# A change to a kernel

A Trainium2 kernel in Tile for eight cores. Each change is traced through the code before it is run; then its result is given, and at the end why.

## The inputs

From the reference program:

~~~python
kernel_name = 'mk_vit_tower_d1_tok_img1024_r4_cdf952'
~~~

The reference program's inputs, by name, type and shape, before any split over the cores:

~~~text
x: bfloat16 [16, 3, 256, 256]
L0_tok_scharr: bfloat16 [2, 1, 3, 3]
L0_attn_W_dq: bfloat16 [256, 64]
L0_attn_W_uq: bfloat16 [64, 256]
L0_attn_W_dkv: bfloat16 [256, 64]
L0_attn_W_uk: bfloat16 [64, 256]
L0_attn_W_uv: bfloat16 [64, 256]
L0_attn_W_o: bfloat16 [256, 256]
L0_ffn_weight: bfloat16 [256, 256]
~~~

## The kernel

This version passes the check below.

~~~python
import concourse.bass as bass
import concourse.tile as tile
from concourse import mybir
from concourse.libnrt import PhysicalAddress
from concourse.replica_groups import get_dma_mask_from_physical, logical_to_physical_core_id
F32 = mybir.dt.float32
F16 = mybir.dt.float16
BF16 = mybir.dt.bfloat16
ALU = mybir.AluOpType
ACT = mybir.ActivationFunctionType
AX = mybir.AxisListType.X
GRAY = (0.2989, 0.587, 0.114)
EPS = 1e-5
def input_shard_spec():
    return {"x": (("core_a", "core_b", "hbm"), None, None, None)}
def kernel(tc, ins, outs):
    nc = tc.nc
    x = ins["x"]
    out = outs[0]
    scharr = ins["L0_tok_scharr"]
    with (
        tc.sbuf_pool(name="const", bufs=1) as cp,
        tc.sbuf_pool(name="work", bufs=2) as wp,
        tc.sbuf_pool(name="pt", bufs=5) as ptp,
        tc.psum_pool(name="ps1", bufs=2) as ps1,
        tc.psum_pool(name="ps2", bufs=3) as ps2,
        tc.psum_pool(name="psm", bufs=1) as psm,
    ):
        with tc.manual_schedule():
            kb = cp.tile([128, 18], BF16, name="kb")
            nc.scalar.dma_start(
                out=kb[:],
                in_=scharr[:, :, :, :].rearrange("e o y x -> (o e y x)").unsqueeze(0).broadcast_to([128, 18]),
            )
            X = cp.tile([128, 2, 2, 3, 256], BF16, name="X")
            Wd = cp.tile([128, 2, 2, 64], BF16, name="Wd")
            WU = cp.tile([128, 512], BF16, name="WU")
            Wo = cp.tile([128, 2, 256], BF16, name="Wo")
            Wf = cp.tile([128, 2, 256], BF16, name="Wf")
            def load_x(b):
                for r in range(2):
                    nc.sync.dma_start(
                        out=X[:, b, r],
                        in_=x[b, :, r * 128 : (r + 1) * 128, :].rearrange("c p w -> p c w"),
                    )
            load_x(0)
            nc.sync.dma_start(out=Wd[:, :, 0], in_=ins["L0_attn_W_dq"][:, :].rearrange("(t p) d -> p t d", p=128))
            nc.sync.dma_start(out=Wd[:, :, 1], in_=ins["L0_attn_W_dkv"][:, :].rearrange("(t p) d -> p t d", p=128))
            nc.sync.dma_start(out=WU[0:64, 0:256], in_=ins["L0_attn_W_uq"][:, :])
            nc.sync.dma_start(out=WU[64:128, 0:256], in_=ins["L0_attn_W_uk"][:, :])
            nc.sync.dma_start(out=WU[64:128, 256:512], in_=ins["L0_attn_W_uv"][:, :])
            nc.sync.dma_start(out=Wf[:], in_=ins["L0_ffn_weight"][:, :].rearrange("(t p) d -> p t d", p=128))
            load_x(1)
            nc.sync.dma_start(out=Wo[:], in_=ins["L0_attn_W_o"][:, :].rearrange("(t p) d -> p t d", p=128))
            warm = cp.tile([128, 1], F32, name="warm")
            nc.vector.memset(warm[:], 1.0)
            nc.scalar.activation(out=warm[:], in_=warm[:], func=ACT.Exp)
            zt = cp.tile([128, 512], BF16, name="zt")
            nc.gpsimd.memset(zt[:].bitcast(F32), 0.0)
            idf = cp.tile([128, 128], F32, name="idf")
            nc.gpsimd.memset(idf[:], 1.0)
            nc.gpsimd.affine_select(
                out=idf[:], in_=idf[:], pattern=[[1, 128]], compare_op=ALU.is_equal, fill=0.0,
                base=0, channel_multiplier=-1,
            )
            band = cp.tile([128, 3, 132], F16, name="band")
            nc.gpsimd.memset(band[:], 1.0)
            for dy in range(3):
                nc.gpsimd.affine_select(
                    out=band[:, dy], in_=band[:, dy], pattern=[[1, 132]], compare_op=ALU.is_equal,
                    fill=0.0, base=-3 + dy, channel_multiplier=-1,
                )
            G = cp.tile([128, 2, 2, 258], F16, name="G")
            nc.gpsimd.memset(G[:, :, :, 0:1], 0.0)
            nc.gpsimd.memset(G[:, :, :, 257:258], 0.0)
            T = cp.tile([128, 6, 386], F16, name="T")
            nc.vector.memset(T[:], 0.0)
            idb = cp.tile([128, 128], BF16, name="idb")
            idh = cp.tile([128, 128], F16, name="idh")
            nc.vector.tensor_copy(out=idb[:], in_=idf[:])
            nc.vector.tensor_copy(out=idh[:], in_=idf[:])
            pm = cp.tile([128, 2], F32, name="pm")
            cst = cp.tile([128, 2], F32, name="cst")
            for par in range(2):
                nc.vector.reduce_sum(
                    out=pm[:, par : par + 1], in_=idf[:].rearrange("p (j a c) -> p j a c", a=2, c=16)[:, :, par, :],
                    axis=mybir.AxisListType.XY,
                )
                nc.vector.reduce_sum(
                    out=cst[:, par : par + 1], in_=idf[:].rearrange("p (j c) -> p j c", c=32)[:, :, 16 - 16 * par], axis=AX
                )
            mf = cp.tile([128, 2, 4, 32], BF16, name="mf")
            for side, (tail, fills) in enumerate(
                (
                    (0.0, (2.0**-49, 2.0**-16, 2.0**17, 2.0**50, 0.0)),
                    (-(2.0**70), (-(2.0**27), -(2.0**-6), -(2.0**-39), -(2.0**-72), 0.0)),
                )
            ):
                nc.gpsimd.memset(mf[:, side], tail)
                for n, fill in enumerate(fills):
                    nc.gpsimd.affine_select(
                        out=mf[:, side], in_=mf[:, side], pattern=[[0, 4], [-4, 32]], compare_op=ALU.is_ge, fill=fill,
                        base=-(4 - n), channel_multiplier=1,
                    )
            NM = [cp.tile([128, 2, 4, 32], F16, name=f"NM{i}") for i in range(4)]
            for i in range(4):
                nc.gpsimd.memset(NM[i][:].bitcast(F32), 0.0)
            VA = [cp.tile([128, 2, 16, 17], F16, name=f"VA{b}") for b in range(2)]
            for b in range(2):
                nc.gpsimd.memset(VA[b][:, :, :, 16:17], 1.0)
            kbf = cp.tile([128, 2, 3, 3], F32, name="kbf")
            nc.vector.tensor_scalar(
                out=kbf[:].rearrange("p e y x -> p (e y x)"), in0=kb[:], scalar1=0.5, scalar2=None, op0=ALU.mult
            )
            P0 = cp.tile([128, 6, 132], F16, name="P0")
            P1 = cp.tile([128, 6, 132], F16, name="P1")
            P2 = cp.tile([128, 6, 132], F16, name="P2")
            def taps(dy, P, eng):
                for i in range(6):
                    k = kbf[:, i // 3, dy, i % 3 : i % 3 + 1]
                    if eng is nc.scalar:
                        eng.activation(out=P[:, i], in_=band[:, dy], func=ACT.Copy, scale=k)
                    else:
                        eng.tensor_scalar(out=P[:, i], in0=band[:, dy], scalar1=k, scalar2=None, op0=ALU.mult)
            def join_taps(e):
                i = slice(3 * e, 3 * e + 3)
                nc.vector.tensor_tensor(out=P1[:, i], in0=P1[:, i], in1=P2[:, i], op=ALU.add)
                nc.vector.tensor_tensor(out=T[:, i, 128:260], in0=P0[:, i], in1=P1[:, i], op=ALU.add)
            def gray(b):
                t0 = wp.tile([128, 2, 256], F32, name="t0")
                t1 = wp.tile([128, 2, 256], F32, name="t1")
                nc.scalar.mul(out=t0[:], in_=X[:, b, :, 0], mul=GRAY[0])
                nc.vector.scalar_tensor_tensor(
                    out=t1[:], in0=X[:, b, :, 1], scalar=GRAY[1], in1=t0[:], op0=ALU.mult, op1=ALU.add
                )
                nc.vector.scalar_tensor_tensor(
                    out=G[:, b, :, 1:257], in0=X[:, b, :, 2], scalar=GRAY[2], in1=t1[:], op0=ALU.mult, op1=ALU.add
                )
            def conv(b):
                E = ps1.tile([128, 2, 512], F32, name="E", tag="s1")
                for r in range(2):
                    for e in range(2):
                        for dx in range(3):
                            nc.tensor.matmul(
                                E[:, r, e * 256 : e * 256 + 256], lhsT=T[:, e * 3 + dx, 130:258],
                                rhs=G[:, b, r, dx : dx + 256], start=(e == 0 and dx == 0), stop=False,
                                skip_group_check=True,
                            )
                for e in range(2):
                    for dx in range(3):
                        last = e == 1 and dx == 2
                        nc.tensor.matmul(
                            E[:, 0, e * 256 : e * 256 + 256], lhsT=T[0:32, e * 3 + dx, 2:130],
                            rhs=G[0:32, b, 1, dx : dx + 256], start=False, stop=last, skip_group_check=True,
                        )
                        nc.tensor.matmul(
                            E[:, 1, e * 256 : e * 256 + 256], lhsT=T[96:128, e * 3 + dx, 258:386],
                            rhs=G[96:128, b, 0, dx : dx + 256], start=False, stop=last, skip_group_check=True,
                            tile_position=(96, 0),
                        )
                return E
            h = [cp.tile([128, 2, 256], F16, name=f"h{b}") for b in range(2)]
            hT = [None, None]
            QT, KT = [None] * 2, [None] * 2
            nhalf = cp.tile([128, 2], F32, name="nhalf")
            nc.vector.memset(nhalf[:], -0.5)
            def rstd(mv, tag):
                ve = wp.tile([128, 2], F32, name=f"ve{tag}")
                rs = wp.tile([128, 2], F32, name=f"rs{tag}")
                nc.vector.tensor_scalar(out=ve[:], in0=mv[:, :, 1], scalar1=EPS, scalar2=None, op0=ALU.add)
                nc.gpsimd.tensor_tensor(out=rs[:], in0=ve[:], in1=nhalf[:], op=ALU.pow)
                return rs
            def absolute(b, E):
                a = wp.tile([128, 2, 512], F16, name="a")
                for r in range(2):
                    nc.scalar.activation(out=a[:, r], in_=E[:, r], func=ACT.Abs)
                return a, wp.tile([128, 2, 6], F32, name="st"), wp.tile([128, 2, 2], F32, name="mv")
            def stats(b, am, r):
                a, st, mv = am
                eng = nc.vector if b == 0 else nc.gpsimd
                eng.tensor_tensor(out=h[b][:, r], in0=a[:, r, 0:256], in1=a[:, r, 256:512], op=ALU.add)
                nc.vector.bn_stats(out=st[:, r], in_=h[b][:, r])
                nc.vector.bn_aggr(out=mv[:, r], in_=st[:, r])
            def norm(b, am, gap=None):
                mv = am[2]
                rs = rstd(mv, "a")
                if gap is not None:
                    gap()
                hn = wp.tile([128, 2, 256], F16, name="hn")
                eng = nc.vector if b == 0 else nc.gpsimd
                for r in range(2):
                    eng.tensor_scalar(
                        out=hn[:, r], in0=h[b][:, r], scalar1=mv[:, r, 0:1], scalar2=rs[:, r : r + 1],
                        op0=ALU.subtract, op1=ALU.mult,
                    )
                return hn
            def transpose_h(b, hn):
                hT[b] = wp.tile([128, 2, 2, 128], F16, name="hT")
                for r in range(2):
                    tps = ps2.tile([128, 2, 128], F16, name="tps", tag="s2")
                    for t in range(2):
                        nc.tensor.transpose(tps[:, t], hn[:, r, t * 128 : (t + 1) * 128], idh[:])
                    if r == 0 or b == 1:
                        nc.scalar.copy(out=hT[b][:, :, r], in_=tps[:])
                    else:
                        nc.vector.tensor_copy(out=hT[b][:, :, r], in_=tps[:])
            qkt = {}
            def project_qk(b, g, home):
                if QT[b] is None:
                    QT[b] = wp.tile([128, 2, 2, 256], F16, name="QT")
                    KT[b] = wp.tile([128, 2, 2, 256], F16, name="KT")
                for w in range(2):
                    pool, tag = home[w]
                    qkt[b, g, w] = pool.tile([128, 256], F32, name=f"qk{tag}", tag=tag)
                    for t in range(2):
                        nc.tensor.matmul(
                            qkt[b, g, w][:], lhsT=WF[:, t, w * 256 + g * 128 : w * 256 + g * 128 + 128],
                            rhs=hT[b][:, t].rearrange("p r c -> p (r c)"), start=(t == 0), stop=(t == 1),
                        )
            def take_q(b, g, par):
                nc.scalar.activation(
                    out=QT[b][:, par, g], in_=qkt[b, g, 0][:], func=ACT.Copy, scale=pm[:, par : par + 1]
                )
            def take_k(b, g, par, eng):
                if eng is nc.vector:
                    eng.tensor_scalar(
                        out=KT[b][:, par, g], in0=qkt[b, g, 1][:], scalar1=pm[:, par : par + 1],
                        scalar2=cst[:, par : par + 1], op0=ALU.mult, op1=ALU.add,
                    )
                else:
                    eng.activation(
                        out=KT[b][:, par, g], in_=qkt[b, g, 1][:], func=ACT.Identity, scale=pm[:, par : par + 1],
                        bias=cst[:, par : par + 1],
                    )
            def project_v(b):
                vps = ps2.tile([128, 2, 256], F32, name="vps", tag="s2")
                for r in range(2):
                    for t in range(2):
                        nc.tensor.matmul(
                            vps[:, r], lhsT=hT[b][:, t, r], rhs=WF[:, t, 512:768], start=(t == 0), stop=(t == 1)
                        )
                nc.scalar.copy(out=VA[b][:, :, :, 0:16], in_=vps[:].rearrange("p r (h d) -> p r h d", d=16))
            quad = lambda k: (k // 8, (k // 4) % 2, (k // 2) % 2)
            s1t, mxt, nmt, r2t, avt, ptt, ont = {}, {}, {}, {}, {}, {}, {}
            Osb = [wp.tile([128, 2, 256], F16, name="Osb") for b in range(2)]
            def p1_ops(k):
                b, g, par = quad(k)
                s1 = ps1.tile([128, 2, 512], F32, name="s1", tag="s1")
                s1t[k] = s1
                ops = [[], []]
                for s in range(2):
                    j = 2 * (k % 2) + s
                    rows = slice(32 * j, 32 * j + 32)
                    ops[s].append(
                        (
                            s1[:, s, 0:384].rearrange("p (a c) -> p a c", c=128)[:, 0:3:2], MQ[rows, 0], MK[rows], True,
                            False, j,
                        )
                    )
                    for q in range(2):
                        ops[s].append(
                            (
                                s1[:, s, 0:128] if q == 0 else s1[:, s, 128:384],
                                QT[b][rows, par, g, q * 128 : q * 128 + 128], KT[b][rows, par, g, 0 : 128 + 128 * q],
                                False, q == 1, j,
                            )
                        )
                return ops
            def p2_ops(k):
                b, g, par = quad(k)
                ops = [[], []]
                ptt[k] = ptp.tile([128, 2, 384], F16, name="PT")
                tiles = []
                wide = ps1.tile([128, 2, 512], F32, name="s1", tag="s1") if k >= 14 else None
                for s in range(2):
                    j = 2 * (k % 2) + s
                    rows = slice(32 * j, 32 * j + 32)
                    s2 = ps2.tile([128, 512], F32, name="s2", tag="s2")[:] if wide is None else wide[:, s]
                    tiles.append(s2 if wide is None else wide)
                    ops[s].append(
                        (
                            s2[:, 0:384].rearrange("p (a c) -> p a c", c=128)[:, 0:3:2], MK[rows, 0], MQ[rows], True,
                            False, j,
                        )
                    )
                    for kk in range(2):
                        ops[s].append(
                            (
                                s2[:, 0:256] if kk == 0 else s2[:, 256:384],
                                KT[b][rows, par, g, kk * 128 : kk * 128 + 128], r2t[k // 2][rows, kk * 128 : 256],
                                False, kk == 1, j,
                            )
                        )
                return ops, tiles
            def emit_mm(lists):
                for step in range(3):
                    for l in lists:
                        o, lhsT, rhs, st, sp, j = l[step]
                        nc.tensor.matmul(
                            o, lhsT=lhsT, rhs=rhs, start=st, stop=sp, skip_group_check=True, tile_position=(32 * j, 0)
                        )
            def reduce(k):
                n = k // 2
                if k % 2 == 0:
                    mxt[n] = wp.tile([128, 4, 3], F32, name="mx")
                a2 = k % 2
                nc.vector.tensor_reduce(
                    out=mxt[n][:, 2 * a2 : 2 * a2 + 2],
                    in_=s1t[k][:, :, 0:384].rearrange("p s (a c) -> p s a c", c=128), axis=AX, op=ALU.max, negate=True,
                )
            def negmax(n):
                c = 16 - 16 * (n % 2)
                nm = NM[n % 4]
                mx = mxt[n]
                nc.vector.tensor_copy(out=nm[:, 0, :, c], in_=mx[:, :, 0])
                nc.vector.tensor_tensor(out=nm[:, 1, :, c], in0=mx[:, :, 1], in1=mx[:, :, 2], op=ALU.min)
            npst = {}
            def nt(n):
                nps = mnt
                npst[n] = nps
                for q in range(2):
                    nc.tensor.transpose(nps[:, q], NM[n % 4][:, q].rearrange("p a c -> p (a c)"), idh[:])
            def r2(n):
                b, g, par = quad(2 * n)
                r2t[n] = wp.tile([128, 256], F16, name="R2")
                nc.vector.tensor_tensor(
                    out=r2t[n][:], in0=npst[n].rearrange("p a c -> p (a c)"), in1=QT[b][:, par, g], op=ALU.add
                )
            def av(k):
                b, g, par = quad(k)
                n = k // 2
                if n not in avt:
                    avt[n] = mav[n % 2]
                o = avt[n]
                PT = ptt[k]
                for s in range(2):
                    j = 2 * (k % 2) + s
                    hg = g * 8 + 2 * j + par
                    nc.tensor.matmul(o[:, 0, j], lhsT=PT[:, s, 0:128], rhs=VA[b][:, 0, hg], start=True, stop=True)
                    nc.tensor.matmul(o[:, 1, j], lhsT=PT[:, s, 128:256], rhs=VA[b][:, 0, hg], start=True, stop=False)
                    nc.tensor.matmul(o[:, 1, j], lhsT=PT[:, s, 256:384], rhs=VA[b][:, 1, hg], start=False, stop=True)
            def post(n):
                b, g, par = quad(2 * n)
                if par == 0:
                    ont[n // 2] = wp.tile([128, 2, 4, 2, 16], F16, name="On")
                rc = wp.tile([128, 2, 4], F32, name="rc")
                nc.vector.reciprocal(out=rc[:], in_=avt[n][:, :, :, 16])
                nc.vector.tensor_tensor(
                    out=ont[n // 2][:, :, :, par], in0=avt[n][:, :, :, 0:16],
                    in1=rc[:].unsqueeze(3).broadcast_to([128, 2, 4, 16]), op=ALU.mult,
                )
            def otrans(u):
                b, g = u // 2, u % 2
                ops = mnt
                for q in range(2):
                    nc.tensor.transpose(ops[:, q], ont[u][:, q].rearrange("p j a c -> p (j a c)"), idh[:])
                nc.scalar.copy(out=Osb[b][:, g], in_=ops.rearrange("p a c -> p (a c)"))
            Ys = [None, None]
            ppt = {}
            def wo(b, g):
                if g == 0:
                    ppt[b] = ps2.tile([128, 2, 256], F32, name="pp", tag="s2")
                for q in range(2):
                    nc.tensor.matmul(
                        ppt[b][:, q], lhsT=Osb[b][:, g, q * 128 : q * 128 + 128], rhs=Woh[:, g],
                        start=(g == 0 and q == 0), stop=(g == 1), skip_group_check=True,
                    )
            def back(b):
                h2 = wp.tile([128, 2, 256], F16, name="h2")
                st = wp.tile([128, 2, 6], F32, name="stb")
                mv = wp.tile([128, 2, 2], F32, name="mvb")
                ve = wp.tile([128, 2], F32, name="veb")
                rs = wp.tile([128, 2], F32, name="rsb")
                nT = wp.tile([128, 2, 2, 128], F16, name="nT")
                Y = wp.tile([128, 2, 256], BF16, name="Y")
                Ys[b] = Y
                for q in range(2):
                    nc.vector.tensor_tensor(out=h2[:, q], in0=ppt[b][:, q], in1=h[b][:, q], op=ALU.add)
                    tps = ps2.tile([128, 2, 128], F16, name="tps2", tag="s2")
                    for t in range(2):
                        nc.tensor.transpose(tps[:, t], h2[:, q, t * 128 : (t + 1) * 128], idh[:])
                    nc.scalar.copy(out=nT[:, :, q], in_=tps[:])
                    nc.vector.bn_stats(out=st[:, q], in_=h2[:, q])
                    nc.vector.bn_aggr(out=mv[:, q], in_=st[:, q])
                    nc.vector.tensor_scalar(
                        out=ve[:, q : q + 1], in0=mv[:, q, 1:2], scalar1=EPS, scalar2=None, op0=ALU.add
                    )
                    nc.gpsimd.tensor_tensor(
                        out=rs[:, q : q + 1], in0=ve[:, q : q + 1], in1=nhalf[:, 0:1], op=ALU.pow
                    )
                for q in range(2):
                    fp = ps2.tile([128, 256], F32, name="fp", tag="s2")
                    for t in range(2):
                        nc.tensor.matmul(fp[:], lhsT=nT[:, t, q], rhs=ST[:, t], start=(t == 0), stop=(t == 1))
                    nc.vector.scalar_tensor_tensor(
                        out=Y[:, q], in0=fp[:], scalar=rs[:, q : q + 1], in1=h2[:, q], op0=ALU.mult, op1=ALU.add
                    )
            wz = psm.tile([128, 512], F32, name="wz", tag="mb")
            def spin(n):
                for i in range(n):
                    nc.tensor.matmul(wz[:], lhsT=zt[:, 0:128], rhs=zt[:], start=True, stop=True)
            spin(13)
            taps(1, P1, nc.vector)
            taps(2, P2, nc.vector)
            gray(0)
            taps(0, P0, nc.scalar)
            join_taps(0)
            join_taps(1)
            tp = ps2.tile([128, 2, 128], BF16, name="tp", tag="s2")
            for t in range(2):
                nc.tensor.transpose(tp[:, t], Wd[:, t].rearrange("p a d -> p (a d)"), idb[:])
            WdT = cp.tile([128, 2, 128], BF16, name="WdT")
            nc.scalar.copy(out=WdT[:], in_=tp[:])
            mps = ps2.tile([128, 2, 128], BF16, name="mps", tag="s2")
            for side in range(2):
                nc.tensor.transpose(mps[:, side], mf[:, side].rearrange("p a c -> p (a c)"), idb[:])
            WF = cp.tile([128, 2, 768], F16, name="WF")
            wqt = ps1.tile([128, 2, 512], F32, name="wq", tag="s1")
            wkt = ps1.tile([128, 2, 512], F32, name="wk", tag="s1")
            for t in range(2):
                nc.tensor.matmul(wqt[:, t, 0:256], lhsT=WdT[0:64, t], rhs=WU[0:64, 0:256], start=True, stop=True)
                nc.tensor.matmul(wkt[:, t], lhsT=WdT[64:128, t], rhs=WU[64:128], start=True, stop=True)
            nc.scalar.mul(out=WF[:, :, 0:256], in_=wqt[:, :, 0:256], mul=0.25 / 64)
            nc.scalar.copy(out=WF[:, :, 256:768], in_=wkt[:])
            spin(4)
            E0 = conv(0)
            gray(1)
            E1 = conv(1)
            MQ = cp.tile([128, 2, 128], BF16, name="MQ")
            MK = cp.tile([128, 2, 128], BF16, name="MK")
            nc.vector.tensor_copy(out=MQ[:], in_=mps[:, 0:1].broadcast_to([128, 2, 128]))
            nc.vector.tensor_copy(out=MK[:], in_=mps[:, 1:2].broadcast_to([128, 2, 128]))
            sg0 = cp.tile([128, 2, 256], F16, name="sg0")
            sg = cp.tile([128, 2, 256], F16, name="sg")
            sgs = cp.tile([128, 2], F32, name="sgs")
            nc.vector.tensor_scalar(out=sg0[:], in0=Wf[:], scalar1=0.0, scalar2=None, op0=ALU.is_lt)
            nc.vector.tensor_scalar(out=sg[:], in0=Wf[:], scalar1=0.0, scalar2=None, op0=ALU.is_gt)
            nc.vector.tensor_tensor(out=sg[:], in0=sg[:], in1=sg0[:], op=ALU.subtract)
            ST = cp.tile([128, 2, 256], F16, name="ST")
            def center_sign():
                nc.vector.reduce_sum(out=sgs[:], in_=sg[:], axis=AX)
                nc.vector.tensor_scalar(out=sgs[:], in0=sgs[:], scalar1=1.0 / 256.0, scalar2=None, op0=ALU.mult)
                for ob in range(2):
                    nc.vector.tensor_scalar(
                        out=sg[:, ob], in0=sg[:, ob], scalar1=sgs[:, ob : ob + 1], scalar2=None, op0=ALU.subtract
                    )
            def transpose_sign():
                sps = ps2.tile([128, 2, 2, 128], F16, name="sps", tag="s2")
                for ib in range(2):
                    for ob in range(2):
                        nc.tensor.transpose(sps[:, ib, ob], sg[:, ob, ib * 128 : (ib + 1) * 128], idh[:])
                nc.scalar.copy(out=ST[:], in_=sps[:].rearrange("p a b c -> p a (b c)"))
            am0 = absolute(0, E0)
            for r in range(2):
                stats(0, am0, r)
            hn0 = norm(0, am0, center_sign)
            transpose_h(0, hn0)
            am1 = absolute(1, E1)
            project_qk(0, 0, ((ps2, "s2"), (ps2, "s2")))
            project_qk(0, 1, ((ps2, "s2"), (psm, "mb")))
            take_q(0, 0, 0)
            take_k(0, 0, 0, nc.vector)
            take_q(0, 0, 1)
            take_k(0, 0, 1, nc.scalar)
            project_v(0)
            Woh = cp.tile([128, 2, 256], F16, name="Woh")
            nc.gpsimd.tensor_copy(out=Woh[:], in_=Wo[:])
            every = [cp.tile([128, 8, 512], BF16, name=f"every{b}") for b in range(2)]
            p2_at = {}
            for n in range(7):
                p2_at[2 * n + 3] = 2 * n + 1
                p2_at[2 * n + 4] = 2 * n
            emit_mm(p1_ops(0))
            for s in range(18):
                lists, new = [], []
                if s + 1 < 16:
                    lists += p1_ops(s + 1)
                if s in p2_at:
                    ops, tiles = p2_ops(p2_at[s])
                    lists += ops
                    new = [(p2_at[s], tiles)]
                if s == 17:
                    for k in (15, 14):
                        ops, tiles = p2_ops(k)
                        lists += ops
                        new.append((k, tiles))
                if lists:
                    emit_mm(lists)
                for k, tiles in new:
                    if k >= 14:
                        nc.scalar.activation(out=ptt[k][:], in_=tiles[0][:, :, 0:384], func=ACT.Exp, scale=64.0)
                    else:
                        for i in range(2):
                            nc.scalar.activation(
                                out=ptt[k][:, i], in_=tiles[i][:, 0:384], func=ACT.Exp, scale=64.0
                            )
                if s < 16:
                    reduce(s)
                    if s % 2 == 1:
                        negmax(s // 2)
                if s - 1 in p2_at:
                    av(p2_at[s - 1])
                if s % 2 == 0 and 2 <= s <= 16:
                    nt(s // 2 - 1)
                    r2(s // 2 - 1)
                if s % 2 == 1 and s >= 5:
                    post((s - 5) // 2)
                if s == 0:
                    take_q(0, 1, 0)
                    take_q(0, 1, 1)
                    take_k(0, 1, 0, nc.vector)
                    stats(1, am1, 0)
                if s == 1:
                    take_k(0, 1, 1, nc.vector)
                    stats(1, am1, 1)
                    mb = psm.tile([128, 512], F32, name="mb")
                    mav = [
                        mb[:, 136 * i : 136 * i + 136].rearrange("p (q j d) -> p q j d", q=2, j=4) for i in range(2)
                    ]
                    mnt = mb[:, 272:400].bitcast(F16).rearrange("p (q c) -> p q c", q=2)
                    hn1 = norm(1, am1)
                    for b in range(2):
                        nc.gpsimd.memset(every[b][:].bitcast(F32), 0.0)
                if s == 3:
                    transpose_h(1, hn1)
                if s == 4:
                    project_qk(1, 0, ((ps2, "s2"), (ps2, "s2")))
                    take_q(1, 0, 0)
                    take_k(1, 0, 0, nc.scalar)
                    take_q(1, 0, 1)
                    take_k(1, 0, 1, nc.vector)
                if s == 5:
                    project_qk(1, 1, ((ps2, "s2"), (ps2, "s2")))
                    take_q(1, 1, 0)
                    take_k(1, 1, 0, nc.scalar)
                    take_q(1, 1, 1)
                    take_k(1, 1, 1, nc.vector)
                if s == 6:
                    project_v(1)
                if s == 8:
                    transpose_sign()
                if s % 4 == 1 and 9 <= s <= 17:
                    u = (s - 9) // 4
                    otrans(u)
                if s == 13:
                    wo(0, 0)
                    wo(0, 1)
                if s == 14:
                    back(0)
            wo(1, 0)
            av(15)
            av(14)
            post(7)
            otrans(3)
            wo(1, 1)
            back(1)
        ov = out[:, :, :].rearrange("(c b) (r p) w -> b r p c w", b=2, p=128)
        with tc.collective(
            replica_groups=[list(range(8))], shared_outs=[every[0][:], every[1][:]], sems=2
        ) as cc:
            for arm in tc.SwitchCoreId([mybir.EngineType.Pool], n=128):
                rank = arm.logical % 8
                base = arm.logical - rank
                dst = PhysicalAddress.from_phys(logical_to_physical_core_id(base), node_id=arm.pa.node_id)
                if rank != 0:
                    mask = get_dma_mask_from_physical(int(arm) % 128, logical_to_physical_core_id(base))
                    for b in range(2):
                        cc.remote_dma(
                            every[b][:, rank], Ys[b][:].rearrange("p r w -> p (r w)"), remote_sem=cc.sems[b], pid=dst.pnc,
                            routing_id=dst.rid, dma_engine_mask=mask,
                        )
                else:
                    inc = 0
                    for o in range(1, 8):
                        m = get_dma_mask_from_physical(logical_to_physical_core_id(base + o), int(arm) % 128)
                        inc += bin(m).count("1")
                    cc.wait_entry_barrier(synchronizes=[every[0][:], every[1][:]])
                    for b in range(2):
                        cc.wait_inc(cc.sems[b], inc, acquire=[every[b][:]])
        for b in range(2):
            ev = every[b][:].rearrange("p c (r w) -> r p c w", r=2)
            yv = Ys[b][:].rearrange("p r w -> r p w")
            for r in range(2):
                eng = nc.sync if r == 0 else nc.scalar
                eng.dma_start(out=ov[b, r, :, 0], in_=yv[r])
                eng.dma_start(out=ov[b, r, :, 1:8], in_=ev[r, :, 1:8])
~~~

## The check

Each version is built for the chip and then run in the instruction-level simulator with its race detector on. The run must end, and the outputs must be finite and agree with the reference within bounds. A version can fail by a data race, a semaphore race, a deadlock, NaN or inf, wrong values, a read of memory that it has not written, or a refusal by the build. The simulator fills memory that was never written with NaN and refuses most reads of bytes that still belong to an earlier tile. Tile gives a tile its slot at its first write; tiles of one tag take their slots in the order in which the code first writes them, while other ready work may be reordered; a deadlock over slots is found when the kernel is built. The race detector takes semaphore waits and drains, with what follows from them, as order. Queue order serves between TensorE's matmuls and transposes, except in the row-tile case below; on another engine it does not order a compute instruction's write after an earlier compute instruction's read, whatever the distance. It also counts as data races, when nothing orders them, two engines on one PSUM bank and 32-partition quadrant, reads included; two matmuls from different row tiles of one tiling mode into one bank and quadrant; and two Pool instructions in which different Q7 cores both read or both write the same 16 partitions, the cores being counted from each operand's start partition. A wait on an engine's compute instruction covers its earlier compute instructions. Most reads of SBUF or PSUM bytes last written under another tensor's name are refused, padding included.

## Change 1, to the kernel above

~~~diff
--- before.py
+++ after.py
@@ -175,12 +175,15 @@
                 for r in range(2):
                     nc.scalar.activation(out=a[:, r], in_=E[:, r], func=ACT.Abs)
                 return a, wp.tile([128, 2, 6], F32, name="st"), wp.tile([128, 2, 2], F32, name="mv")
-            def stats(b, am, r):
-                a, st, mv = am
+            def edges(b, am):
                 eng = nc.vector if b == 0 else nc.gpsimd
-                eng.tensor_tensor(out=h[b][:, r], in0=a[:, r, 0:256], in1=a[:, r, 256:512], op=ALU.add)
-                nc.vector.bn_stats(out=st[:, r], in_=h[b][:, r])
-                nc.vector.bn_aggr(out=mv[:, r], in_=st[:, r])
+                for r in range(2):
+                    eng.tensor_tensor(out=h[b][:, r], in0=am[0][:, r, 0:256], in1=am[0][:, r, 256:512], op=ALU.add)
+            def stats(src, st, mv):
+                for r in range(2):
+                    nc.vector.bn_stats(out=st[:, r], in_=src[:, r])
+                for r in range(2):
+                    nc.vector.bn_aggr(out=mv[:, r], in_=st[:, r])
             def norm(b, am, gap=None):
                 mv = am[2]
                 rs = rstd(mv, "a")
@@ -196,27 +199,32 @@
                 return hn
             def transpose_h(b, hn):
                 hT[b] = wp.tile([128, 2, 2, 128], F16, name="hT")
-                for r in range(2):
-                    tps = ps2.tile([128, 2, 128], F16, name="tps", tag="s2")
-                    for t in range(2):
-                        nc.tensor.transpose(tps[:, t], hn[:, r, t * 128 : (t + 1) * 128], idh[:])
-                    if r == 0 or b == 1:
-                        nc.scalar.copy(out=hT[b][:, :, r], in_=tps[:])
-                    else:
-                        nc.vector.tensor_copy(out=hT[b][:, :, r], in_=tps[:])
+                if b == 0:
+                    for r in range(2):
+                        tps = ps2.tile([128, 2, 128], F16, name="tps", tag="s2")
+                        for t in range(2):
+                            nc.tensor.transpose(tps[:, t], hn[:, r, t * 128 : (t + 1) * 128], idh[:])
+                        if r == 0:
+                            nc.scalar.copy(out=hT[b][:, :, r], in_=tps[:])
+                        else:
+                            nc.vector.tensor_copy(out=hT[b][:, :, r], in_=tps[:])
+                else:
+                    tps = ps2.tile([128, 2, 2, 128], F16, name="tps", tag="s2")
+                    for r in range(2):
+                        for t in range(2):
+                            nc.tensor.transpose(tps[:, t, r], hn[:, r, t * 128 : (t + 1) * 128], idh[:])
+                    nc.scalar.copy(out=hT[b][:], in_=tps[:])
             qkt = {}
-            def project_qk(b, g, home):
+            def project_qk(b, g, w, pool, tag):
                 if QT[b] is None:
                     QT[b] = wp.tile([128, 2, 2, 256], F16, name="QT")
                     KT[b] = wp.tile([128, 2, 2, 256], F16, name="KT")
-                for w in range(2):
-                    pool, tag = home[w]
-                    qkt[b, g, w] = pool.tile([128, 256], F32, name=f"qk{tag}", tag=tag)
-                    for t in range(2):
-                        nc.tensor.matmul(
-                            qkt[b, g, w][:], lhsT=WF[:, t, w * 256 + g * 128 : w * 256 + g * 128 + 128],
-                            rhs=hT[b][:, t].rearrange("p r c -> p (r c)"), start=(t == 0), stop=(t == 1),
-                        )
+                qkt[b, g, w] = pool.tile([128, 256], F32, name=f"qk{tag}", tag=tag)
+                for t in range(2):
+                    nc.tensor.matmul(
+                        qkt[b, g, w][:], lhsT=WF[:, t, w * 256 + g * 128 : w * 256 + g * 128 + 128],
+                        rhs=hT[b][:, t].rearrange("p r c -> p (r c)"), start=(t == 0), stop=(t == 1),
+                    )
             def take_q(b, g, par):
                 nc.scalar.activation(
                     out=QT[b][:, par, g], in_=qkt[b, g, 0][:], func=ACT.Copy, scale=pm[:, par : par + 1]
@@ -314,23 +322,23 @@
                 mx = mxt[n]
                 nc.vector.tensor_copy(out=nm[:, 0, :, c], in_=mx[:, :, 0])
                 nc.vector.tensor_tensor(out=nm[:, 1, :, c], in0=mx[:, :, 1], in1=mx[:, :, 2], op=ALU.min)
-            npst = {}
             def nt(n):
-                nps = mnt
-                npst[n] = nps
+                b, g, par = quad(2 * n)
+                nc.tensor.matmul(
+                    mnt[:], lhsT=idh[:], rhs=QT[b][:, par, g], start=True, stop=False, skip_group_check=True
+                )
                 for q in range(2):
-                    nc.tensor.transpose(nps[:, q], NM[n % 4][:, q].rearrange("p a c -> p (a c)"), idh[:])
-            def r2(n):
-                b, g, par = quad(2 * n)
+                    nc.tensor.matmul(
+                        mnt[:, q * 128 : q * 128 + 128], lhsT=NM[n % 4][:, q].rearrange("p a c -> p (a c)"),
+                        rhs=idh[:], start=False, stop=True, skip_group_check=True,
+                    )
                 r2t[n] = wp.tile([128, 256], F16, name="R2")
-                nc.vector.tensor_tensor(
-                    out=r2t[n][:], in0=npst[n].rearrange("p a c -> p (a c)"), in1=QT[b][:, par, g], op=ALU.add
-                )
+                nc.scalar.copy(out=r2t[n][:], in_=mnt[:])
             def av(k):
                 b, g, par = quad(k)
                 n = k // 2
                 if n not in avt:
-                    avt[n] = mav[n % 2]
+                    avt[n] = mav
                 o = avt[n]
                 PT = ptt[k]
                 for s in range(2):
@@ -351,7 +359,7 @@
                 )
             def otrans(u):
                 b, g = u // 2, u % 2
-                ops = mnt
+                ops = mops
                 for q in range(2):
                     nc.tensor.transpose(ops[:, q], ont[u][:, q].rearrange("p j a c -> p (j a c)"), idh[:])
                 nc.scalar.copy(out=Osb[b][:, g], in_=ops.rearrange("p a c -> p (a c)"))
@@ -365,36 +373,45 @@
                         ppt[b][:, q], lhsT=Osb[b][:, g, q * 128 : q * 128 + 128], rhs=Woh[:, g],
                         start=(g == 0 and q == 0), stop=(g == 1), skip_group_check=True,
                     )
-            def back(b):
-                h2 = wp.tile([128, 2, 256], F16, name="h2")
-                st = wp.tile([128, 2, 6], F32, name="stb")
-                mv = wp.tile([128, 2, 2], F32, name="mvb")
-                ve = wp.tile([128, 2], F32, name="veb")
-                rs = wp.tile([128, 2], F32, name="rsb")
-                nT = wp.tile([128, 2, 2, 128], F16, name="nT")
-                Y = wp.tile([128, 2, 256], BF16, name="Y")
-                Ys[b] = Y
-                for q in range(2):
-                    nc.vector.tensor_tensor(out=h2[:, q], in0=ppt[b][:, q], in1=h[b][:, q], op=ALU.add)
-                    tps = ps2.tile([128, 2, 128], F16, name="tps2", tag="s2")
-                    for t in range(2):
-                        nc.tensor.transpose(tps[:, t], h2[:, q, t * 128 : (t + 1) * 128], idh[:])
-                    nc.scalar.copy(out=nT[:, :, q], in_=tps[:])
-                    nc.vector.bn_stats(out=st[:, q], in_=h2[:, q])
-                    nc.vector.bn_aggr(out=mv[:, q], in_=st[:, q])
-                    nc.vector.tensor_scalar(
-                        out=ve[:, q : q + 1], in0=mv[:, q, 1:2], scalar1=EPS, scalar2=None, op0=ALU.add
-                    )
-                    nc.gpsimd.tensor_tensor(
-                        out=rs[:, q : q + 1], in0=ve[:, q : q + 1], in1=nhalf[:, 0:1], op=ALU.pow
-                    )
-                for q in range(2):
-                    fp = ps2.tile([128, 256], F32, name="fp", tag="s2")
-                    for t in range(2):
-                        nc.tensor.matmul(fp[:], lhsT=nT[:, t, q], rhs=ST[:, t], start=(t == 0), stop=(t == 1))
-                    nc.vector.scalar_tensor_tensor(
-                        out=Y[:, q], in0=fp[:], scalar=rs[:, q : q + 1], in1=h2[:, q], op0=ALU.mult, op1=ALU.add
-                    )
+            bk = [{}, {}]
+            def back_tiles(b):
+                v = bk[b]
+                v["h2"] = wp.tile([128, 2, 256], F16, name="h2")
+                v["st"] = wp.tile([128, 2, 6], F32, name="stb")
+                v["mv"] = wp.tile([128, 2, 2], F32, name="mvb")
+                v["ve"] = wp.tile([128, 2], F32, name="veb")
+                v["rs"] = wp.tile([128, 2], F32, name="rsb")
+                v["nT"] = wp.tile([128, 2, 2, 128], F16, name="nT")
+                Ys[b] = wp.tile([128, 2, 256], BF16, name="Y")
+            def back_h2(b, q):
+                nc.vector.tensor_tensor(out=bk[b]["h2"][:, q], in0=ppt[b][:, q], in1=h[b][:, q], op=ALU.add)
+            def back_t(b, q):
+                tps = ps2.tile([128, 2, 128], F16, name="tps2", tag="s2")
+                for t in range(2):
+                    nc.tensor.transpose(tps[:, t], bk[b]["h2"][:, q, t * 128 : (t + 1) * 128], idh[:])
+                nc.scalar.copy(out=bk[b]["nT"][:, :, q], in_=tps[:])
+            def back_stats(b, q):
+                v = bk[b]
+                nc.vector.bn_stats(out=v["st"][:, q], in_=v["h2"][:, q])
+                nc.vector.bn_aggr(out=v["mv"][:, q], in_=v["st"][:, q])
+                nc.vector.tensor_scalar(
+                    out=v["ve"][:, q : q + 1], in0=v["mv"][:, q, 1:2], scalar1=EPS, scalar2=None, op0=ALU.add
+                )
+                nc.gpsimd.tensor_tensor(
+                    out=v["rs"][:, q : q + 1], in0=v["ve"][:, q : q + 1], in1=nhalf[:, 0:1], op=ALU.pow
+                )
+            def back_ffn(b, q):
+                bk[b][q] = ps2.tile([128, 256], F32, name="fp", tag="s2")
+                for t in range(2):
+                    nc.tensor.matmul(
+                        bk[b][q][:], lhsT=bk[b]["nT"][:, t, q], rhs=ST[:, t], start=(t == 0), stop=(t == 1)
+                    )
+            def back_y(b, q):
+                v = bk[b]
+                nc.vector.scalar_tensor_tensor(
+                    out=Ys[b][:, q], in0=v[q][:], scalar=v["rs"][:, q : q + 1], in1=v["h2"][:, q], op0=ALU.mult,
+                    op1=ALU.add,
+                )
             wz = psm.tile([128, 512], F32, name="wz", tag="mb")
             def spin(n):
                 for i in range(n):
@@ -450,14 +467,30 @@
                     for ob in range(2):
                         nc.tensor.transpose(sps[:, ib, ob], sg[:, ob, ib * 128 : (ib + 1) * 128], idh[:])
                 nc.scalar.copy(out=ST[:], in_=sps[:].rearrange("p a b c -> p a (b c)"))
+            ST = cp.tile([128, 2, 256], F16, name="ST")
+            def center_sign():
+                nc.vector.reduce_sum(out=sgs[:], in_=sg[:], axis=AX)
+                nc.vector.tensor_scalar(out=sgs[:], in0=sgs[:], scalar1=1.0 / 256.0, scalar2=None, op0=ALU.mult)
+                for ob in range(2):
+                    nc.vector.tensor_scalar(
+                        out=sg[:, ob], in0=sg[:, ob], scalar1=sgs[:, ob : ob + 1], scalar2=None, op0=ALU.subtract
+                    )
+            def transpose_sign():
+                sps = ps2.tile([128, 2, 2, 128], F16, name="sps", tag="s2")
+                for ib in range(2):
+                    for ob in range(2):
+                        nc.tensor.transpose(sps[:, ib, ob], sg[:, ob, ib * 128 : (ib + 1) * 128], idh[:])
+                nc.scalar.copy(out=ST[:], in_=sps[:].rearrange("p a b c -> p a (b c)"))
             am0 = absolute(0, E0)
-            for r in range(2):
-                stats(0, am0, r)
+            edges(0, am0)
+            stats(h[0], am0[1], am0[2])
             hn0 = norm(0, am0, center_sign)
             transpose_h(0, hn0)
             am1 = absolute(1, E1)
-            project_qk(0, 0, ((ps2, "s2"), (ps2, "s2")))
-            project_qk(0, 1, ((ps2, "s2"), (psm, "mb")))
+            project_qk(0, 0, 0, ps2, "s2")
+            project_qk(0, 0, 1, ps2, "s2")
+            project_qk(0, 1, 0, ps2, "s2")
+            project_qk(0, 1, 1, psm, "mb")
             take_q(0, 0, 0)
             take_k(0, 0, 0, nc.vector)
             take_q(0, 0, 1)
@@ -466,24 +499,52 @@
             Woh = cp.tile([128, 2, 256], F16, name="Woh")
             nc.gpsimd.tensor_copy(out=Woh[:], in_=Wo[:])
             every = [cp.tile([128, 8, 512], BF16, name=f"every{b}") for b in range(2)]
+            def send(b):
+                with tc.collective(
+                    replica_groups=[list(range(8))], shared_outs=[every[b][:]], sems=1
+                ) as cc:
+                    (sem,) = cc.sems
+                    for arm in tc.SwitchCoreId([mybir.EngineType.Pool], n=128):
+                        rank = arm.logical % 8
+                        base = arm.logical - rank
+                        dst = PhysicalAddress.from_phys(logical_to_physical_core_id(base), node_id=arm.pa.node_id)
+                        if rank != 0:
+                            mask = get_dma_mask_from_physical(int(arm) % 128, logical_to_physical_core_id(base))
+                            cc.remote_dma(
+                                every[b][:, rank], Ys[b][:].rearrange("p r w -> p (r w)"), remote_sem=sem,
+                                pid=dst.pnc, routing_id=dst.rid, dma_engine_mask=mask,
+                            )
+                        else:
+                            inc = 0
+                            for o in range(1, 8):
+                                m = get_dma_mask_from_physical(logical_to_physical_core_id(base + o), int(arm) % 128)
+                                inc += bin(m).count("1")
+                            cc.wait_entry_barrier(synchronizes=[every[b][:]])
+                            cc.wait_inc(sem, inc, acquire=[every[b][:]])
+            ov = out[:, :, :].rearrange("(c b) (r p) w -> b r p c w", b=2, p=128)
+            def store(b):
+                ev = every[b][:].rearrange("p c (r w) -> r p c w", r=2)
+                yv = Ys[b][:].rearrange("p r w -> r p w")
+                for r in range(2):
+                    nc.sync.dma_start(out=ov[b, r, :, 0], in_=yv[r])
+                for r in range(2):
+                    nc.sync.dma_start(out=ov[b, r, :, 1:8], in_=ev[r, :, 1:8])
             p2_at = {}
             for n in range(7):
-                p2_at[2 * n + 3] = 2 * n + 1
-                p2_at[2 * n + 4] = 2 * n
+                p2_at[2 * n + 3] = [2 * n + 1]
+                p2_at[2 * n + 4] = [2 * n]
+            p2_at[17] = [15, 14]
             emit_mm(p1_ops(0))
-            for s in range(18):
+            for s in range(19):
+                if s % 2 == 0 and 2 <= s <= 16:
+                    nt(s // 2 - 1)
                 lists, new = [], []
                 if s + 1 < 16:
                     lists += p1_ops(s + 1)
-                if s in p2_at:
-                    ops, tiles = p2_ops(p2_at[s])
+                for k in p2_at.get(s, []):
+                    ops, tiles = p2_ops(k)
                     lists += ops
-                    new = [(p2_at[s], tiles)]
-                if s == 17:
-                    for k in (15, 14):
-                        ops, tiles = p2_ops(k)
-                        lists += ops
-                        new.append((k, tiles))
+                    new.append((k, tiles))
                 if lists:
                     emit_mm(lists)
                 for k, tiles in new:
@@ -498,89 +559,79 @@
                     reduce(s)
                     if s % 2 == 1:
                         negmax(s // 2)
-                if s - 1 in p2_at:
-                    av(p2_at[s - 1])
-                if s % 2 == 0 and 2 <= s <= 16:
-                    nt(s // 2 - 1)
-                    r2(s // 2 - 1)
-                if s % 2 == 1 and s >= 5:
-                    post((s - 5) // 2)
+                if s % 2 == 0 and s >= 6:
+                    post((s - 6) // 2)
+                for k in p2_at.get(s - 1, []):
+                    av(k)
                 if s == 0:
                     take_q(0, 1, 0)
                     take_q(0, 1, 1)
-                    take_k(0, 1, 0, nc.vector)
-                    stats(1, am1, 0)
+                    edges(1, am1)
                 if s == 1:
-                    take_k(0, 1, 1, nc.vector)
-                    stats(1, am1, 1)
+                    take_k(0, 1, 0, nc.scalar)
+                    take_k(0, 1, 1, nc.scalar)
                     mb = psm.tile([128, 512], F32, name="mb")
-                    mav = [
-                        mb[:, 136 * i : 136 * i + 136].rearrange("p (q j d) -> p q j d", q=2, j=4) for i in range(2)
-                    ]
-                    mnt = mb[:, 272:400].bitcast(F16).rearrange("p (q c) -> p q c", q=2)
+                    mav = mb[:, 0:136].rearrange("p (q j d) -> p q j d", q=2, j=4)
+                    mnt = mb[:, 256:512]
+                    mops = mb[:, 256:384].bitcast(F16).rearrange("p (q c) -> p q c", q=2)
+                    stats(h[1], am1[1], am1[2])
                     hn1 = norm(1, am1)
                     for b in range(2):
                         nc.gpsimd.memset(every[b][:].bitcast(F32), 0.0)
                 if s == 3:
                     transpose_h(1, hn1)
                 if s == 4:
-                    project_qk(1, 0, ((ps2, "s2"), (ps2, "s2")))
+                    project_qk(1, 0, 0, ps2, "s2")
                     take_q(1, 0, 0)
+                    take_q(1, 0, 1)
+                if s == 5:
+                    project_qk(1, 0, 1, ps2, "s2")
                     take_k(1, 0, 0, nc.scalar)
-                    take_q(1, 0, 1)
-                    take_k(1, 0, 1, nc.vector)
-                if s == 5:
-                    project_qk(1, 1, ((ps2, "s2"), (ps2, "s2")))
-                    take_q(1, 1, 0)
-                    take_k(1, 1, 0, nc.scalar)
-                    take_q(1, 1, 1)
-                    take_k(1, 1, 1, nc.vector)
-                if s == 6:
+                    take_k(1, 0, 1, nc.scalar)
+                if s == 7:
                     project_v(1)
                 if s == 8:
+                    project_qk(1, 1, 0, ps2, "s2")
+                    take_q(1, 1, 0)
+                    take_q(1, 1, 1)
+                if s == 9:
+                    project_qk(1, 1, 1, ps2, "s2")
+                    take_k(1, 1, 0, nc.scalar)
+                    take_k(1, 1, 1, nc.scalar)
+                if s == 11:
                     transpose_sign()
                 if s % 4 == 1 and 9 <= s <= 17:
-                    u = (s - 9) // 4
-                    otrans(u)
-                if s == 13:
+                    otrans((s - 9) // 4)
+                if s == 14:
+                    back_tiles(0)
                     wo(0, 0)
                     wo(0, 1)
-                if s == 14:
-                    back(0)
+                if s == 15:
+                    back_h2(0, 0)
+                    back_h2(0, 1)
+                if s == 16:
+                    back_t(0, 0)
+                    back_t(0, 1)
+                    back_stats(0, 0)
+                    back_stats(0, 1)
+                if s == 17:
+                    back_ffn(0, 0)
+                    back_ffn(0, 1)
+                    back_y(0, 0)
+                    back_y(0, 1)
+                    send(0)
+            post(7)
             wo(1, 0)
-            av(15)
-            av(14)
-            post(7)
             otrans(3)
+            store(0)
             wo(1, 1)
-            back(1)
-        ov = out[:, :, :].rearrange("(c b) (r p) w -> b r p c w", b=2, p=128)
-        with tc.collective(
-            replica_groups=[list(range(8))], shared_outs=[every[0][:], every[1][:]], sems=2
-        ) as cc:
-            for arm in tc.SwitchCoreId([mybir.EngineType.Pool], n=128):
-                rank = arm.logical % 8
-                base = arm.logical - rank
-                dst = PhysicalAddress.from_phys(logical_to_physical_core_id(base), node_id=arm.pa.node_id)
-                if rank != 0:
-                    mask = get_dma_mask_from_physical(int(arm) % 128, logical_to_physical_core_id(base))
-                    for b in range(2):
-                        cc.remote_dma(
-                            every[b][:, rank], Ys[b][:].rearrange("p r w -> p (r w)"), remote_sem=cc.sems[b], pid=dst.pnc,
-                            routing_id=dst.rid, dma_engine_mask=mask,
-                        )
-                else:
-                    inc = 0
-                    for o in range(1, 8):
-                        m = get_dma_mask_from_physical(logical_to_physical_core_id(base + o), int(arm) % 128)
-                        inc += bin(m).count("1")
-                    cc.wait_entry_barrier(synchronizes=[every[0][:], every[1][:]])
-                    for b in range(2):
-                        cc.wait_inc(cc.sems[b], inc, acquire=[every[b][:]])
-        for b in range(2):
-            ev = every[b][:].rearrange("p c (r w) -> r p c w", r=2)
-            yv = Ys[b][:].rearrange("p r w -> r p w")
-            for r in range(2):
-                eng = nc.sync if r == 0 else nc.scalar
-                eng.dma_start(out=ov[b, r, :, 0], in_=yv[r])
-                eng.dma_start(out=ov[b, r, :, 1:8], in_=ev[r, :, 1:8])
+            back_tiles(1)
+            for q in range(2):
+                back_h2(1, q)
+                back_t(1, q)
+                back_stats(1, q)
+            for q in range(2):
+                back_ffn(1, q)
+                back_y(1, q)
+            send(1)
+            store(1)
~~~

### Trace

1. The hunks in order.
 - `edges`/`stats`: the add is split from the statistics (`h`, `a`, `st`, `mv`).
 - `transpose_h`: for b=1, one `tps` tile [128,2,2,128] F16, tag "s2".
 - `project_qk`: one `w` per call.
 - `nt`: identity matmul of QT plus two NM matmuls into `mnt` (F32, columns 256:512 of `mb`), then an ACT copy to `R2`; `r2` and `npst` go.
 - `av`: a single `mav`. `otrans`: `mops`.
 - `back` is cut into pieces sharing `bk`.
 - `ST`, `center_sign`, `transpose_sign` are defined a second time.
 - `send` (collective, sems=1) and `store` per b.
 - The loop runs to s=18; posts, takes, projections and the sign transpose move; the tail and the single collective are replaced.

2. Duplicate `ST`. Do two tiles contend for the one slot of `cp`? The first handle is never written, and a tile takes its slot at its first write. `transpose_sign` writes and `back_ffn` reads the later binding. `center_sign` runs in `norm(0, am0, center_sign)`, after the second definition. Nothing is left of this.

3. Statistics. `edges(0, am0)` writes both halves of `h[0]`, and `stats(h[0], am0[1], am0[2])` then reads them. For b=1, `edges(1, am1)` runs on Pool at s=0 and `stats(h[1], ...)` on DVE at s=1. All operands are SBUF, which Pool can access. Both `mv` halves are aggregated before `norm` reads `mv[:, :, 1]`.

4. `transpose_h` for b=1. `tps[:, t, r]` matches `hT[b]`'s (t, r, column) layout. It is 512 F16 values, 1 KiB, in one bank. The output dtype equals the input dtype, as a transpose needs. `nc.scalar.copy(out=hT[b][:], in_=tps[:])` reads only written bytes.

5. `nt` arithmetic. `mnt[:]` receives idh.T @ QT, which is QT [128,256], with start=True. The halves `mnt[:, q*128 : q*128+128]` then add NM[:, q].T with start=False. The Trainium skill's PSUM page says a matmul without `first_mm` adds where the bit is set. Does another start clear the bits in between? The three matmuls are consecutive in the code on TensorE, and MATMULs keep program order. `av` issues start=True into the same bank, but each of its start/continue pairs is also consecutive, and a clear removes bits, not data. So finished sums at columns 0:136 survive `nt`, and the reverse holds too. Identity products of F16 are exact in F32, and the copy rounds the sum to F16 just as the old add did. All of `mnt` is written before it is read.

6. Slot "mb" (one buffer). Occupants: `wz`, then `qkt[0,1,1]`, then `mb`. `qkt[0,1,1]` is read by both `take_k(0, 1, ...)` calls at s=1. The first write of `mb` is `nt(0)` at s=2, later in code. `mav`, `mnt`, `mops` are bound at s=1, before their first use. The slot chain closes.

7. One `mav` instead of two: can group n+1 overwrite group n before `post(n)`? `p2_at[2n+3]=[2n+1]` and `p2_at[2n+4]=[2n]`, so `av(2n+1)` runs at s=2n+4 and `av(2n)` at 2n+5. `post(n)` runs at 2n+6, ahead of the `av` loop in that iteration. First trip: av(1) s=4, av(0) s=5, post(0) s=6, then av(3). Middle: av(7) s=10, av(6) s=11, post(3) s=12, then av(9). Last: av(13) s=16, av(12) s=17; at s=18 post(6), then av(15), av(14); post(7) after the loop. Each post sees j=0..3 complete, and the next write is a tracked write-after-read.

8. `mops` overlays columns 256:384. `otrans` at s=9, 13, 17 comes after `nt` of the even step before it and its ACT copy, and before the next `nt`. It transposes and copies 256 F16 values; the next `nt` rewrites the F32 region with start=True. The views belong to one tile, so the dependencies are tracked. Bank collisions: DVE reads `mav`, ACT reads `mnt`, TensorE writes both, in one bank. Tile serializes any same-bank pair of two engines within a tensor, reads included. These matmuls span all 128 rows, so no pair of row tiles meets there.

9. Producers. `nt(n)` at s=2n+2 follows `negmax(n)` at 2n+1, and `p2_ops` uses R2 at 2n+3 and 2n+4. R2's two buffers suffice, since n+2 starts at 2n+6. Quad 4 needs K(0,1,0) in `p1_ops(4)` at s=3: taken at s=1. Quad 8 at s=7: Q at s=4, K at s=5. Quad 12 at s=11: Q at s=8, K at s=9. V for b=1 is copied at s=7, and its first `av` is at s=12. `On`: post(0) s=6, post(1) s=8, otrans(0) s=9; post(3) s=12, otrans(1) s=13; post(5) s=16, otrans(2) s=17. `wo(0, ...)` at s=14 follows two finished `Osb` halves.

10. Tag "s2", three slots. Up to s=3 the old qk and vps tiles are read. s=3: A0, A1, `tps`. s=4: B0 after A0, B1 after A1, qk after `tps`. s=5: C0, C1, then the K tile after qk. s=7, 8, 9 and 11 add one short-lived tile each. s=14: D0, D1, `pp`. s=15: F0 and F1 after D0 and D1, then `back_h2` reads `pp`. s=16: H0 after `pp`, H1 after F0, then two `tps2` after F1 and H0. s=17: `fp` after H1 and the first `tps2`. Tail: `pp` of b=1 after the second `tps2`, two `tps2` after the two `fp`, then `fp` after `pp`, which `back_h2(1, 1)` has read. Every release precedes in the code. Tag "s1": `p1_ops(s+1)` at s needs `reduce(s-1)`; the two wide tiles at s=17 need reduces 14 and 15. No cycle.

11. `back` pieces. `back_tiles(0)` precedes the uses; `back_t` at s=16 follows both `back_h2`; `ST` is written at s=11, before `back_ffn` at s=17; `rs` is written at s=16, before `back_y`. For b=1 the same order holds within the loops. The two-buffer `wp` tags hold both b.

12. `send`. `Ys[0]` is complete before `send(0)`. Can Pool hang on rank 0? It waits there for seven peers, whose `send(0)` depends on their own data and rank 0's entry into this same collective. Rank 0's later Pool work (`rs` for b=1) is needed by its own `send(1)` only, and both calls come in one order on every core. `inc` sums the same masks as before, on one semaphore per call. `every[b]` was zeroed at s=1, and `wait_entry_barrier(synchronizes=[every[b][:]])` and `acquire` name it. The collective now sits inside `manual_schedule`; how the builder treats that, and its reuse of semaphores, is not printed.

13. `store`. `store(0)` comes after `send(0)` and `store(1)` after `send(1)`. Their DMAs write columns 0 and 1:8 of separate b and r, so no output bytes overlap. `every` is fully written by the memset even on ranks that receive nothing.

14. Weighing. No printed line leads to a failure. The riskiest new access is reuse of the single `mav`, closed by `post((s - 6) // 2)` standing before the `av` loop. The remaining doubt is the collective within the manual schedule. The forecast is a pass.

Verdict before the run: it passes the check (chance of passing: 76 in 100).

### Result

The version failed with a semaphore race.

~~~text
concourse.bass_interp.WorkerRaceCondition: Worker process crashed during simulation: 1 (exit code 1), 2 (exit code 1), 3 (exit code 1), 4 (exit code 1), 5 (exit code 1), 6 (exit code 1), 7 (exit code 1)
Worker 1 raised bass_rust.SemaphoreRace: Pool (I-990) waits for semaphore $255 monotonic_255 >= 16, which can be met by core 0 (I-983) (incremented it to 2), core 2 (I-983) (incremented it to 4), core 5 (I-983) (incremented it to 6), core 1 (I-983) (incremented it to 8), core 4 (I-983) (incremented it to 10), core 3 (I-983) (incremented it to 12), core 6 (I-983) (incremented it to 14), core 7 (I-983) (incremented it to 16) and also by core 6 (I-983) (incremented it to 14), core 7 (I-983) (incremented it to 16), core 1 (I-1194) (incremented it to 18), core 3 (I-1194) (incremented it to 20), cor [cut]
(The other workers' errors are in this exception's `raised`, and on stderr.)
~~~

## Trying a fix

The message, cut after core 3 (I-1194), says that Pool I-990 of worker 1 can see $255 reach 16 in two ways: from all eight I-983 increments of 2, or with I-1194 increments in place of some of them. These are likely the entry signals of `send(0)` and `send(1)`. The change opens `tc.collective` once per b. A sending core learns from its own count that all entered, but not that core 0 has received every I-983 signal or passed its wait. Its second signal follows neither. Only rank 0 receives data, so local waits cannot order this. A repair must supply one entry for both sends. One collective with `sems=2` around the steps 17 and 18 and the tail keeps the early transfer; for that the loop body becomes a function.

~~~diff
--- before.py
+++ after.py
@@ -501,25 +501,22 @@
             every = [cp.tile([128, 8, 512], BF16, name=f"every{b}") for b in range(2)]
             def send(b):
-                with tc.collective(
-                    replica_groups=[list(range(8))], shared_outs=[every[b][:]], sems=1
-                ) as cc:
-                    (sem,) = cc.sems
-                    for arm in tc.SwitchCoreId([mybir.EngineType.Pool], n=128):
-                        rank = arm.logical % 8
-                        base = arm.logical - rank
-                        dst = PhysicalAddress.from_phys(logical_to_physical_core_id(base), node_id=arm.pa.node_id)
-                        if rank != 0:
-                            mask = get_dma_mask_from_physical(int(arm) % 128, logical_to_physical_core_id(base))
-                            cc.remote_dma(
-                                every[b][:, rank], Ys[b][:].rearrange("p r w -> p (r w)"), remote_sem=sem,
-                                pid=dst.pnc, routing_id=dst.rid, dma_engine_mask=mask,
-                            )
-                        else:
-                            inc = 0
-                            for o in range(1, 8):
-                                m = get_dma_mask_from_physical(logical_to_physical_core_id(base + o), int(arm) % 128)
-                                inc += bin(m).count("1")
-                            cc.wait_entry_barrier(synchronizes=[every[b][:]])
-                            cc.wait_inc(sem, inc, acquire=[every[b][:]])
+                for arm in tc.SwitchCoreId([mybir.EngineType.Pool], n=128):
+                    rank = arm.logical % 8
+                    base = arm.logical - rank
+                    dst = PhysicalAddress.from_phys(logical_to_physical_core_id(base), node_id=arm.pa.node_id)
+                    if rank != 0:
+                        mask = get_dma_mask_from_physical(int(arm) % 128, logical_to_physical_core_id(base))
+                        cc.remote_dma(
+                            every[b][:, rank], Ys[b][:].rearrange("p r w -> p (r w)"), remote_sem=cc.sems[b],
+                            pid=dst.pnc, routing_id=dst.rid, dma_engine_mask=mask,
+                        )
+                    else:
+                        inc = 0
+                        for o in range(1, 8):
+                            m = get_dma_mask_from_physical(logical_to_physical_core_id(base + o), int(arm) % 128)
+                            inc += bin(m).count("1")
+                        if b == 0:
+                            cc.wait_entry_barrier(synchronizes=[every[0][:], every[1][:]])
+                        cc.wait_inc(cc.sems[b], inc, acquire=[every[b][:]])
             ov = out[:, :, :].rearrange("(c b) (r p) w -> b r p c w", b=2, p=128)
             def store(b):
@@ -536,5 +533,10 @@
             p2_at[17] = [15, 14]
             emit_mm(p1_ops(0))
-            for s in range(19):
+            mb = psm.tile([128, 512], F32, name="mb")
+            mav = mb[:, 0:136].rearrange("p (q j d) -> p q j d", q=2, j=4)
+            mnt = mb[:, 256:512]
+            mops = mb[:, 256:384].bitcast(F16).rearrange("p (q c) -> p q c", q=2)
+            hns = {}
+            def step(s):
                 if s % 2 == 0 and 2 <= s <= 16:
                     nt(s // 2 - 1)
@@ -571,14 +573,10 @@
                     take_k(0, 1, 0, nc.scalar)
                     take_k(0, 1, 1, nc.scalar)
-                    mb = psm.tile([128, 512], F32, name="mb")
-                    mav = mb[:, 0:136].rearrange("p (q j d) -> p q j d", q=2, j=4)
-                    mnt = mb[:, 256:512]
-                    mops = mb[:, 256:384].bitcast(F16).rearrange("p (q c) -> p q c", q=2)
                     stats(h[1], am1[1], am1[2])
-                    hn1 = norm(1, am1)
+                    hns[1] = norm(1, am1)
                     for b in range(2):
                         nc.gpsimd.memset(every[b][:].bitcast(F32), 0.0)
                 if s == 3:
-                    transpose_h(1, hn1)
+                    transpose_h(1, hns[1])
                 if s == 4:
                     project_qk(1, 0, 0, ps2, "s2")
@@ -621,17 +619,24 @@
                     back_y(0, 1)
                     send(0)
-            post(7)
-            wo(1, 0)
-            otrans(3)
-            store(0)
-            wo(1, 1)
-            back_tiles(1)
-            for q in range(2):
-                back_h2(1, q)
-                back_t(1, q)
-                back_stats(1, q)
-            for q in range(2):
-                back_ffn(1, q)
-                back_y(1, q)
-            send(1)
+            for s in range(17):
+                step(s)
+            with tc.collective(
+                replica_groups=[list(range(8))], shared_outs=[every[0][:], every[1][:]], sems=2
+            ) as cc:
+                step(17)
+                step(18)
+                post(7)
+                wo(1, 0)
+                otrans(3)
+                store(0)
+                wo(1, 1)
+                back_tiles(1)
+                for q in range(2):
+                    back_h2(1, q)
+                    back_t(1, q)
+                    back_stats(1, q)
+                for q in range(2):
+                    back_ffn(1, q)
+                    back_y(1, q)
+                send(1)
             store(1)
~~~

With one entry, each core likely raises $255 once per peer, so no later signal can stand in for a missing one. Each b keeps its own data semaphore and `acquire`, and both `every` buffers are zeroed before the entry. `mb` still takes its slot at its first write in step 2. The new risk is the builder's treatment of two core switches, ordinary work and `store(0)` inside one collective, and of rank 0's second arm without an entry wait. A pass stays likelier than not. Chance of passing: 70 in 100.

The patched version passed the check.

The run confirms that one collective around both sends removes the race, and it supports the try's reading of the signals as entry signals, which the message does not name. Worker 1 cannot be counting data there: rank 0 sends no data, while $255 on worker 1 gains 2 from each of the eight cores. The try's "must supply one entry" is too strict: an order that puts each core's second signal after every other core's first wait, or after the increments which that wait counts, would serve as well. The patch cures the fault: the second entry is gone. It gives up the separate entry of `send(1)`, so `every[1]` must be ready at the first one; `send(0)` and `store(0)` stay early. Moving the `mb` tile was not tested alone, and the patched version was not run on a chip.

## Why change 1 failed

The rule comes from the message and the check: a wait must not be meetable by different sets of increments, unless order excludes the others. The kernel before the change opened one collective, so its entry barrier was counted once. `cc.wait_inc` did not order the second entries of the seven ranks that only send: by default it executes nothing, and it stands only in rank 0's arm. Whether this reuse would give wrong data on a chip is not shown; what is printed is the detector's objection.

The trace in hindsight. Step 12 went wrong. It asked whether Pool can hang and closed with "both calls come in one order on every core". Order on each core says nothing about one core's second entry against another's first wait, and the step never tested that. It also said that rank 0 "waits there for seven peers"; by default `cc.wait_inc` executes nothing and itself holds no engine, and what Pool waits for there is the entry barrier. Nor is rank 0's `rs` for b=1 needed by its `send(1)`, whose arm sends nothing: it is needed by `back_y`, for `store(1)`. Its "one semaphore per call" counted `cc.sems` and left out the entry barrier's own semaphore, and it set the question of reuse aside as not printed.

The printed code showed enough to suspect it: the passing kernel opened a single collective for both outputs, the new one opens two, with seven ranks only sending, and `cc.wait_entry_barrier(` names an entry barrier for each. Step 14's "No printed line leads to a failure" fell with step 12. Its remaining doubt, the collective within the manual schedule, was not the fault: the patched version keeps its collective there, with ordinary work inside it, and passes.

To carry over. When one collective is split into two in a kernel for several cores, check the entry barrier's semaphore as well as the data semaphores: ask whether each second signal is ordered after the other core's first wait, or after all the increments which that wait counts. Either is enough; with neither, it is a race if both signals raise the same semaphore.
